# A change to a kernel

A Trainium2 kernel in raw Bass for eight cores. Each change is traced through the code before it is run; then its result is given, and at the end why.

## The inputs

The reference program's inputs, by name, type and shape, before any split over the cores:

~~~text
L0_attn_x: float32 [4, 4096, 1024]
L0_attn_ln1_w: float32 [1024]
L0_attn_ln1_b: float32 [1024]
L0_attn_qkv_w: float32 [3072, 1024]
L0_attn_qkv_b: float32 [3072]
L0_attn_proj_w: float32 [1024, 1024]
L0_attn_proj_b: float32 [1024]
L0_attn_ln2_w: float32 [1024]
L0_attn_ln2_b: float32 [1024]
L0_attn_fc1_w: float32 [4096, 1024]
L0_attn_fc1_b: float32 [4096]
L0_attn_fc2_w: float32 [1024, 4096]
L0_attn_fc2_b: float32 [1024]
L0_ffn_w1: float32 [8, 1024, 512]
L0_ffn_b1: float32 [8, 512]
L0_ffn_w2: float32 [8, 512, 1024]
L0_ffn_b2: float32 [8, 1024]
L0_ffn_centroids: float32 [8, 1024]
L0_ffn_w_route: float32 [8, 1024]
L0_c: float32 [4, 1024]
L0_wmod: float32 [1024, 6144]
~~~

## The kernel

This version passes the check below. Parts that the changes do not touch are left out, as marked.

~~~python
import numpy as np
import ml_dtypes
import concourse.bass as bass
import concourse.mybir as mybir
from concourse.bass_utils import run_bass_kernel_spmd
F32 = mybir.dt.float32
BF16 = mybir.dt.bfloat16
U32 = mybir.dt.uint32
AF = mybir.ActivationFunctionType
ALU = mybir.AluOpType
AX = mybir.AxisListType
ts = bass.ts
D = 1024
TOK = 128
NT_OWN = 16
NT_EXT = 18
HEADS = 16
WIN = 384
DFF = 4096
NEXP = 8
DEXP = 512
EPS = 1e-5
NT_A = 10
CAP_A = 384
CAP_B = 256
FAR = 1e6
NT_ALL = NT_OWN + CAP_A // 128
LW = 10
# ... lines 29 to 35 left out
        self.base = 0
    def bump(self, k=1):
        self.n += k
        return (self, k)
class Emitter:
# ... lines 41 to 47 left out
    def op(self, eng, fn, inc=None):
        if inc is None:
            self.on(eng, fn)
        else:
            sem, k = inc
            self.on(eng, lambda e, f=fn, s=sem.h, kk=k: f(e).then_inc(s, kk))
class Arena:
    def __init__(self, nc, base, top):
        b0 = (base + 31) & ~31
        nbytes = ((top - b0) // 32) * 32
        big = nc.alloc_sbuf_tensor_at("arena", [128, nbytes], mybir.dt.uint8,
                                      offset=b0)
        self.views = {d: big.bitcast(d).ap() for d in (F32, BF16, U32)}
        self.base = 0
        self.top = nbytes
        self.off = 0
    def alloc(self, name, shape, dtype):
        esz = 2 if dtype == BF16 else 4
        elems = int(np.prod(shape[1:]))
        off = (self.off + 31) & ~31
        assert off + elems * esz <= self.top, (
            f"SBUF arena overflow: {name} {elems * esz}B at {off}")
        c0 = off // esz
        self.off = off + elems * esz
        return self.views[dtype][0:shape[0], c0:c0 + elems]
    def again(self, a, dtype):
        esz = 2 if a.dtype == BF16 else 4
        to = 2 if dtype == BF16 else 4
        c0 = a.offset % a.ap[0][0]
        n = a.ap[1][1]
        return self.views[dtype][0:a.ap[0][1], c0 * esz // to:(c0 + n) * esz // to]
def build_program():
    nc = bass.Bass("TRN2", target_bir_lowering=False, detect_race_conditions=False)
    def din(name, shape, dtype=F32):
        return nc.dram_tensor(name, list(shape), dtype, kind="ExternalInput").ap()
# ... lines 83 to 100 left out
    b1_fm_in = din("b1_fm_in", [128, 32])
# ... lines 102 to 110 left out
    def scr(name, shape, dtype=F32):
        return nc.dram_tensor(name, list(shape), dtype, kind="Internal").ap()
    s_h = scr("s_h", [NT_OWN, TOK, D])
    s_x1 = scr("s_x1", [NT_OWN, TOK, D])
    s_s2 = scr("s_s2", [NT_OWN, TOK, D])
    s_modrow = scr("s_modrow", [1, 4 * D])
    s_w = scr("s_w", [32, TOK, 4 * D], BF16)
    s_h2 = scr("s_h2", [NT_OWN * TOK, D], BF16)
    s_l = [scr("s_la", [NEXP * CAP_A, LW], U32),
           scr("s_lb", [NEXP * CAP_B, LW], U32)]
    y_out = nc.dram_tensor("y", [NT_ALL * TOK, D], F32, kind="ExternalOutput").ap()
# ... lines 122 to 125 left out
    ident_bf = sb("ident_bf", [128, 128], BF16)
    ident32 = sb("ident32", [128, 128], F32)
    b2_bf = sb("b2_bf", [NEXP, D], BF16)
    rw_bf = sb("rw_bf", [128, 128], BF16)
    repl = sb("repl", [128, 4 * D], F32)
# ... lines 131 to 136 left out
    def rs(i):
        return repl[:, i * D:(i + 1) * D]
    A = Arena(nc, nc.sbuf_base, nc.sbuf_top)
# ... lines 140 to 143 left out
    def bf(i):
        if i < 4:
            return pairs_ps[i // 2].ap()[:, (i % 2) * 512:(i % 2) * 512 + 512]
        return banks[i - 4].ap()
    def bb(i):
        if i < 4:
            return pairs_ps[i // 2].bitcast(BF16).ap()[
                :, (i % 2) * 1024:(i % 2) * 1024 + 1024]
        return banks[i - 4].bitcast(BF16).ap()
    E = Emitter()
    sem_stack = []
    def _alloc_sem(name):
        cm = nc.semaphore(name)
        h = cm.__enter__()
        sem_stack.append(cm)
        return Sem(h)
# ... lines 160 to 167 left out
    def barrier():
        for eng in ENGS:
            E.op(eng, lambda e: e.drain(), inc=BAR.bump())
        tgt = BAR.n
        for eng in ENGS:
            E.wait(eng, BAR, tgt)
    ES = {e: _alloc_sem(f"ev_{e}") for e in ("tensor", "vector", "scalar",
                                             "gpsimd")}
    had = {}
    def need(eng, *toks):
        for tk in toks:
            if tk is None or had.get((eng, id(tk[0])), 0) >= tk[1]:
                continue
            had[(eng, id(tk[0]))] = tk[1]
            E.wait(eng, tk[0], tk[1])
    def run(eng, fn, *toks):
        need(eng, *toks)
        E.op(eng, fn, inc=ES[eng].bump())
        return (ES[eng], ES[eng].n)
    def quiet(eng, fn, *toks):
        need(eng, *toks)
        E.on(eng, fn)
    def move(eng, dst, src, sem, *toks):
        need(eng, *toks)
        E.op(eng, lambda e: e.dma_start(dst, src), inc=sem.bump(16))
        return (sem, sem.n)
    def mms(out, pairs, *toks):
        n = len(pairs)
        for i, (l, r) in enumerate(pairs):
            fn = (lambda e, l=l, r=r, i=i: e.matmul(
                out, l, r, start=(i == 0), stop=(i == n - 1)))
            if i < n - 1:
                quiet("tensor", fn, *(toks if i == 0 else ()))
        return run("tensor", fn, *(toks if n == 1 else ()))
    def transposes(dst, src, n, *toks):
        for c in range(n):
            fn = (lambda e, c=c: e.transpose(
                dst[:, ts(c, 128)], src[:, ts(c, 128)], ident_bf[:, :]))
            if c < n - 1:
                quiet("tensor", fn, *(toks if c == 0 else ()))
        return run("tensor", fn, *(toks if n == 1 else ()))
# ... lines 209 to 217 left out
    def v3(a, n):
        return a.rearrange("p (c w) -> p c w", c=n)
# ... lines 220 to 222 left out
    A.off = A.base
# ... lines 224 to 229 left out
    A.off = off_k
    wmod_a = A.alloc("wmod_a", [128, 8 * 2048], BF16)
    A.off = off_k2
# ... lines 233 to 239 left out
    A.off = off_h
# ... lines 241 to 243 left out
    A.off = off_p
# ... lines 245 to 272 left out
    wm3 = v3(wmod_a, 8)
# ... lines 274 to 281 left out
    T_cast = {}
    def narrow(i, sem):
# ... lines 284 to 289 left out
        T_cast[i] = move("gpsimd", v3(s_w[i], 4 if i % 2 else 8), src, sem)
    dsem = {n: _alloc_sem(f"d_{n}") for n in (
# ... lines 292 to 295 left out
    T_c = move("sync", cfm[:, :], c_fm[:, :], dsem["c"])
    T_ln1 = move("scalar", lnfm[:, :], ln1_fm[:, :], dsem["ln1"])
    T_qkbin = move("scalar", qkb[:, :], qkvb_fm[:, :], dsem["qkb"])
    T_id = move("scalar", ident_bf[:, :], ident_bf_in[:, :], dsem["id"])
    T_xl, T_a, T_hst, T_hrdy, T_tr = {}, {}, {}, {}, {}
    def load_x(e):
        T_xl[e] = move("sync", xr[e % 3][:, :], x_ext[ts(e, 128), :],
                       dsem[f"x{e % 3}"], T_a.get(e - 3), T_hst.get(e - 3))
    for e_ in range(3):
        load_x(e_)
    move("sync", wr_st[:, :], wroute_fm[:, :], dsem["cen"])
    T_cen = move("sync", cent[:, :], cent_in[:, :], dsem["cen"])
    T_ln2 = move("sync", lnfm2[:, :], ln2_fm[:, :], dsem["ln2"])
    T_fb = move("sync", fc1b_fm[:, :], fc1b_fm_in[:, :], dsem["fb"])
    T_i32 = move("sync", ident32[:, :], ident32_in[:, :], dsem["i32"])
    T_wm = [move("gpsimd", wm3[:, 2 * i:2 * i + 2, :],
                 wmod_s[:, 2 * i:2 * i + 2, 0:2048], dsem[f"wm{i}"])
# ... lines 313 to 315 left out
    for nm in ("K", "V", "Q"):
        T_w[nm] = move("gpsimd", wq3[:, :, COL[nm]:COL[nm] + 1024],
                       wqkv_s[:, :, COL[nm]:COL[nm] + 1024], dsem["w" + nm])
    T_wp = move("gpsimd", wp3, wproj_s, dsem["wP"])
    T_pb = move("gpsimd", projb_bf[0:1, :], projb_row[0:1, :], dsem["pb"])
    T_mk = move("gpsimd", mask_bf[0:1, :], maskrow[0:1, :], dsem["mk"])
    T_b2 = move("gpsimd", b2_bf[:, :], b2_in[:, :], dsem["b2"])
    T_mq, T_mld, T_mrow = {}, {}, {}
    wq4 = v3(wmod_q, 8)
    def load_mod(i):
        T_mld[i] = move("gpsimd", wq4, wmod_s[:, :, 2048 + 256 * i:2304 + 256 * i],
                        dsem["wq"], T_mq.get(i - 1))
    load_mod(0)
    for i in range(4):
        narrow(i, dsem[f"c{i}"])
# ... lines 331 to 337 left out
    for k in range(8):
        for n in range(4):
            fn = (lambda e, k=k, n=n: e.matmul(
# ... lines 341 to 369 left out
    def ln_parts(e):
        x = xr[e % 3]
        sx, sh = stx[e % 2], sth[e % 2]
# ... lines 373 to 384 left out
        def p4():
            if 1 <= e <= 16:
                T_hst[e] = move("sync", s_h[e - 1, :, :], x[:, :],
                                dsem[f"sh{e % 3}"], T_hrdy[e])
# ... lines 389 to 411 left out
    def qk_unit(g, kind, m):
        t0 = 4 * g
        nt = min(4, NT_EXT - t0)
        lo, hi = 0, nt
        if kind == "Q":
            lo, hi = max(1, t0) - t0, min(17, t0 + nt) - t0
# ... lines 418 to 421 left out
        tk = mms(bf(FB[i])[:, 0:n],
                 [(wq3[:, k, c:c + 128], aT3[g % 2][:, k, lo * 128:hi * 128])
                  for k in range(8)], fdone[i], T_ws[kind],
                 *[T_aT[t0 + j] for j in range(lo, hi)])
        def evac():
            ring, dst = (8, qT3) if kind == "Q" else (12, kT3)
            p0 = ((t0 + lo) % ring) * 128
            fdone[i] = run("scalar", lambda en: en.activation(
                dst[:, m, p0:p0 + n], bf(FB[i])[:, 0:n], AF.Identity,
                bias=qkb[:, c // 128:c // 128 + 1],
# ... lines 432 to 438 left out
        tk = mms(bf(FB[i])[:, :],
                 [(aT3[g % 2][:, k, ts(e % 4, 128)],
                   wq3[:, k, 2048 + n * 512:2048 + n * 512 + 512])
                  for k in range(8)], fdone[i], T_ws["V"], T_aT[e])
# ... lines 443 to 457 left out
    def s_pair(p):
        e, pl = pr(p)
        toks = [T_ex.get(p - 2), T_Q[(e // 4, pl)]]
# ... lines 461 to 468 left out
        for hh in range(2):
            r = slice(hh * 64, hh * 64 + 64)
            b = bf((p % 2) * 2 + hh)
            for j, a, n in runs_:
                last = (hh == 1 and j + n == 3 and masked is None)
                fn = (lambda en, r=r, b=b, j=j, a=a, n=n: en.matmul(
# ... lines 475 to 482 left out
        if masked is not None:
            for hh in range(2):
                b = bf((p % 2) * 2 + hh)
                fn = (lambda en, b=b: en.matmul(
# ... lines 487 to 493 left out
    def softmax_pair(p):
# ... lines 495 to 499 left out
        for hh in range(2):
            T_ex[p] = run("scalar", lambda en, hh=hh: en.activation(
                Pb[p % 2][:, hh * WIN:(hh + 1) * WIN],
                bf((p % 2) * 2 + hh)[:, 0:WIN], AF.Exp,
                bias=nmax[p % 2][:, hh:hh + 1],
# ... lines 505 to 511 left out
    def pv_pair(p):
        e, pl = pr(p)
        toks = [T_cp[p]] + [T_V[(e - 1 + j, pl // 4)] for j in range(3)]
        if pl % 4 == 0:
            toks.append(T_oe.get((p - 4) // 4))
        for hh in range(2):
            hd = 2 * pl + hh
            for j in range(3):
                fn = (lambda en, hh=hh, hd=hd, j=j: en.matmul(
# ... lines 521 to 547 left out
    def proj_unit(e, n):
# ... lines 549 to 551 left out
        tk = mms(bf(FB[i])[:, :],
                 [(aoT[e % 2][:, ts(k, 128)], wp3[:, k, ts(n, 512)])
                  for k in range(8)]
                 + [(ones_bf[0:1, 0:128], c1_bf[0:1, ts(n, 512)])],
                 fdone[i], T_aoT[e], T_wp, T_c1s["c1"])
        if n == 1:
            T_pj[e] = tk
        def evac():
# ... lines 560 to 562 left out
            if n == 1:
                T_x1st[t] = move("sync", s_x1[t, :, :], h2[t % 2][:, :],
                                 dsem[f"s1{t % 2}"], T_x1[t])
        return evac
    def load_h(t):
        T_h2l[t] = move("sync", h2[t % 2][:, :], s_h[t, :, :],
                        dsem[f"h{t % 2}"], T_hst[t + 1], T_x1st.get(t - 2),
# ... lines 570 to 609 left out
        tk = mms(bf(FB[i])[0:1, :],
                 [(vb_bf[:, k:k + 1], wp3[:, k, ts(n, 512)]) for k in range(8)]
                 + [(ones_bf[0:1, 0:1], projb_bf[0:1, ts(n, 512)])],
                 T_c1s["vb"], T_wp, T_pb, T_ones, fdone[i])
# ... lines 614 to 620 left out
    tk = run("scalar", lambda e: e.activation(
        cssq[0:8, :], cent[0:8, :], AF.Square, accum_out=css[0:8, 0:1]), T_cen)
    tk = run("gpsimd", lambda e: e.tensor_scalar(
        css[0:8, 1:2], css[0:8, 0:1], 1e-24, None, ALU.max), tk)
    tk = run("gpsimd", lambda e: e.tensor_tensor(
        css[0:8, 0:1], css[0:8, 1:2], nhalf[0:8, :], ALU.pow), tk, T_nhalf)
    T_cn = run("vector", lambda e: e.tensor_scalar(
        cnorm_bf[0:8, :], cent[0:8, :], css[0:8, 0:1], None, ALU.mult), tk)
    def router_unit():
        i = fcnt[0] % 2
        fcnt[0] += 1
        for c in range(8):
            tk2 = run("tensor", lambda e, c=c: e.transpose(
# ... lines 634 to 640 left out
        tk = run("vector", lambda e: e.scalar_tensor_tensor(
            tmp, g, -1.0, g, ALU.mult, ALU.max), tok)
        tk = run("vector", lambda e: e.tensor_scalar(
            tmp, tmp, 0.25, None, ALU.max), tk)
        tk = run("vector", lambda e: e.tensor_scalar(
            g, g, 0.0, 2.0, ALU.is_ge, ALU.mult), tk)
        return run("vector", lambda e: e.scalar_tensor_tensor(
            g, g, -1.0, tmp, ALU.add, ALU.mult), tk)
    def mod_unit(i):
# ... lines 650 to 658 left out
        def evac():
            tk = fdone[fi] = run("scalar", lambda e: e.activation(
                g, bf(FB[fi])[0:1, 0:256], AF.Identity,
                bias=1.0 if j == 2 else 0.0), T_mq[i], T_mrow.get(i - 1))
            if j in (0, 3):
                tk = clamp(g, mrow[0:1, 256:512], tk)
            T_mrow[i] = move("sync", s_modrow[0:1, ts(i, 256)], g, dsem["mr"], tk)
# ... lines 666 to 669 left out
    for h in range(2):
        move("scalar", s_l[h][:, :], (spare_a, spare_b)[h][:, :], dsem["z"])
    def fill(k):
# ... lines 673 to 675 left out
        move("scalar", x, src, dsem["z"], T_z)
    off_a = A.off
    A.off = A.base
    wfc1_bf = A.alloc("wfc1_bf", [128, 8 * DFF], BF16)
    wfc2_bf = A.alloc("wfc2_bf", [128, 32 * D], BF16)
    x1r = [A.alloc(f"x1r{i}", [128, D], F32) for i in range(4)]
    zb = A.alloc("zb", [128, D], BF16)
    zT = [A.alloc(f"zT{i}", [128, 8 * 256], BF16) for i in range(2)]
    off_z = A.off
    lg_all = A.alloc("lg_all", [128, NT_OWN * 8], F32)
    mk_all = A.alloc("mk_all", [128, NT_OWN * 16], F32)
    vm_all = A.alloc("vm_all", [128, NT_OWN * 8], F32)
    idx_all = A.alloc("idx_all", [128, NT_OWN * 2], U32)
    macc = [A.alloc(f"macc{i}", [128, 8], BF16) for i in range(2)]
    base_c = A.alloc("base_c", [128, 16], F32)
    onesq = A.alloc("onesq", [128, 128], BF16)
    off_r = A.off
    xres = [A.alloc(f"xres{i}", [128, D], F32) for i in range(2)]
# ... lines 694 to 705 left out
    past = A.alloc("past", [128, 8], F32)
    prod = A.alloc("prod", [128, 16], F32)
    pick = A.alloc("pick", [128, 2], F32)
    garg = [A.alloc(f"garg{i}", [128, 16], F32) for i in range(2)]
# ... lines 710 to 721 stand in the diff
        for h in range(2):
            reg = e.alloc_register(f"bound{h}")
            e.reg_mov(reg, NEXP * CAP[h] - 1)
            bound[h] = e.snap(reg)
# ... lines 726 to 738 stand in the diff
        T_m1[t] = move("sync", x1r[t % 4][:, :], s_x1[t, :, :],
                       msem[f"x{t % 4}"], T_s2st.get(t - 4), T_u.get(t - 4),
                       *toks)
    def load_res(t):
        T_res[t] = move("sync", xres[t % 2][:, :], x_ext[ts(t + 1, 128), :],
# ... lines 744 to 750 stand in the diff
                     [(wf1[:, 8 * q + k, ts(m % 4, 128)], lnb2_bf[:, k:k + 1])
                      for k in range(8)], T_f1[q], T_lnb2, T_b1s.get(q - 1), tok)
        T_b1s[q] = run("vector", lambda e: e.tensor_tensor(
            fc1b_fm[:, 4 * q:4 * q + 4], bf(b)[:, 64 + 4 * q:68 + 4 * q],
# ... lines 755 to 759 left out
    def prep_parts(t, *toks):
        x, st, g = x1r[t % 4], stz[t % 4], t // 2
        tk = {}
        def p1():
            tk["s"] = ln_stats(x, st, T_m1[t])
            tk["r"] = ln_rstd(st, st[:, 14:15], tk["s"])
        def p2():
            T_zb[t] = run("vector", lambda en: en.tensor_scalar(
                zb[:, :], x[:, :], st[:, 12:13], st[:, 14:15],
# ... lines 769 to 777 stand in the diff
    def z_unit(t):
        i = fcnt[0] % 2
        fcnt[0] += 1
        T_zt[t] = transposes(bb(FB[i]), zb, 8, T_zb[t], fdone[i])
# ... lines 782 to 791 left out
    T_f1, T_f2 = {}, {}
    A.off = off_a
# ... lines 794 to 805 left out
    for p in range(0, NP + 6):
# ... lines 807 to 840 left out
        if p % 8 == 6 and p // 8 < 16:
            if p // 8 >= 4:
                narrow(p // 8, dsem[f"c{p // 8}"])
        if 113 <= p < 119:
            assert not queue and not lnq
            q = p - 113
            T_f1[q] = move("sync", wqkv_bf[:, ts(q, 4096)], s_w[2 * q],
                           dsem[f"f1{q}"], T_cast[2 * q], T_qkvdone)
# ... lines 849 to 857 left out
        if p == 128:
            for q in range(3):
                T_f2[q] = move("sync", kT[:, ts(q, 4096)], s_w[2 * q + 1],
                               msem[f"f2{q}"], T_cast[2 * q + 1], T_S[NP - 1])
# ... lines 862 to 879 left out
        if p < NP:
            t_pair(p)
        if 0 <= p - 1 < NP:
            pv_pair(p - 1)
# ... lines 884 to 889 stand in the diff
                           msem[f"f2{q}"], T_cast[2 * q + 1])
        if q == 3:
            T_row = [move("sync", rs(i), wide(j), msem[f"r{i}"])
                     for i, j in ((0, 2), (1, 1), (2, 0))]
            T_tri = move("sync", tri[:, :], tri_in[:, :], msem["tr"])
            T_ti = move("sync", ent[:, :], ent_in[:, :], msem["ti"])
            T_bc = move("sync", base_c[:, :], base_in[:, :], msem["bc"])
        if q in (3, 4):
            T_f1[q + 3] = move("sync", wfc1_bf[:, ts(q + 3, 4096)],
                               s_w[2 * q + 6], msem[f"f1{q + 3}"],
                               T_cast[2 * q + 6])
# ... lines 901 to 907 stand in the diff
        g, m = divmod(mu, 32)
        b = 2 + mu % 2
        T_mu1[mu] = mms(bf(b)[:, 0:256],
                        [(wf1[:, m // 4 * 8 + k, ts(m % 4, 128)], zT3[g % 2][:, k, :])
                         for k in range(8)], T_ge.get(mu - 2),
                        T_zTe[2 * g], T_zTe[2 * g + 1], T_w1s[m // 4])
        T_ge[mu] = run("scalar", lambda e: e.activation(
            tT[mu % 4][:, :], bf(b)[:, 0:256], AF.Gelu,
            bias=fc1b_fm[:, m:m + 1]), T_mu1[mu], T_2.get(mu - 4),
# ... lines 917 to 935 left out
    def take_out(g):
        for lt in range(2):
            t = 2 * g + lt
            for n in range(2):
                T_pa[(t, n)] = run("vector", lambda e, lt=lt, n=n, t=t:
                                   e.tensor_tensor(
                                       x1r[t % 4][:, ts(n, 512)],
                                       bf(4 + 2 * lt + n)[:, :],
                                       x1r[t % 4][:, ts(n, 512)], ALU.add),
                                   T_2o[t], T_zb[t])
    def out_parts(t):
# ... lines 947 to 961 stand in the diff
            tk["s"] = ln_stats(y, st, T_s2[t])
            tk["r"] = ln_rstd(st, st[:, 14:15], tk["s"])
# ... lines 964 to 977 stand in the diff
    def route_parts(t):
        hb, rn, h = h2b[t % 2], rin[t % 2], 0 if t < NT_A else 1
        lg = lg_all[:, ts(t, 8)]
        vm = vm_all[:, ts(t, 8)]
        mk = mk_all[:, ts(t, 16)]
        ga = garg[t % 2]
        tk = {}
        def p1():
# ... lines 986 to 994 stand in the diff
            tk["rn"] = run("gpsimd", lambda e: e.tensor_tensor(
                rn[:, 2:3], rn[:, 1:2], nhalf[:, :], ALU.pow), tk["x"], T_nhalf)
        def p3():
            T_lg[t] = mms(bf(1)[:, 0:16],
# ... lines 999 to 1032 left out
        def p6():
# ... lines 1034 to 1052 left out
                idx_all[:, ts(t, 2)], pick[:, :], -1.0, pick[:, :], ALU.mult,
                ALU.max), tk["s"])
            tk["g1"] = run("vector", lambda e: e.tensor_scalar(
                ent32[:, t * LW + 2:(t + 1) * LW], ga[:, 0:8], 0.5, 0.5, ALU.mult,
                ALU.add), tk["th"], T_ti)
# ... lines 1058 to 1064 stand in the diff
                    ent[:, ts(t, LW)], None, bounds_check=bound[h],
# ... lines 1066 to 1071 stand in the diff
            fold(mu // 4 + 1)
        if mu < 256:
            fc1(mu)
        if mu >= 2:
            fc2(mu - 2)
# ... lines 1077 to 1264 stand in the diff
    E.streams = {e: [] for e in ENGS}
    barrier()
    A.off = off_e
    hrow = [A.alloc(f"hrow{i}", [128, D], BF16) for i in range(2)]
    hTd = A.alloc("hTd", [128, D], BF16)
# ... lines 1270 to 1273 left out
    gx = [A.alloc(f"gx{i}", [128, 8 * NT_OWN], F32) for i in range(2)]
    gs = A.alloc("gs", [128, 2 * NT_OWN], F32)
    gTb = A.alloc("gTb", [8, NT_OWN * TOK], BF16)
    assert A.off <= off_z
# ... lines 1278 to 1285 stand in the diff
                                            [0, 8]])
    va = vm_all[:, :]
    v0 = bass.AP(va.tensor, va.offset, [[va.ap[0][0], 128], [8, 16]])
    v1 = bass.AP(va.tensor, va.offset + 1, [[va.ap[0][0], 128], [8, 16]])
    l3, x3, m3 = v3(lg_all, 16), v3(gx[0], 16), v3(gx[1], 16)
    tk = run("vector", lambda e: e.tensor_tensor(x3, l3, over(v0), ALU.subtract))
    tk = run("scalar", lambda e: e.activation(gx[0][:, :], gx[0][:, :], AF.Exp),
             tk)
    tk2 = run("vector", lambda e: e.tensor_tensor(m3, l3, over(v1), ALU.is_ge))
    tk = run("vector", lambda e: e.tensor_tensor(
        gx[0][:, :], gx[0][:, :], gx[1][:, :], ALU.mult), tk, tk2)
    tk = run("vector", lambda e: e.reduce_sum(gs[:, 0:16], x3, axis=AX.X), tk)
    tk = run("vector", lambda e: e.reciprocal(gs[:, 16:32], gs[:, 0:16]), tk)
# ... lines 1299 to 1302 left out
        tk = run("tensor", lambda e, t=t: e.transpose(
            bf(0)[0:8, 0:128], gx[0][:, ts(t, 8)], ident32[:, :]), T_gd, prev,
            T_i32)
# ... lines 1306 to 1310 left out
    for t in range(NT_OWN):
        tk = move("sync", hrow[t % 2][:, :], s_h2[ts(t, 128), :], fsem[f"h{t % 2}"],
                  f_tt.get(t - 2))
        T_sd = move("sync", sd[:, :], s_s2[t, :, :], fsem["s"], f_ost.get(t - 1))
# ... lines 1315 to 1317 left out
        for ex in range(NEXP):
# ... lines 1319 to 1338 left out
            f_e[(t, ex)] = tk
        for nn in range(2):
            f_o[t] = run("tensor", lambda e, nn=nn, t=t: e.matmul(
                bf(4 + nn)[:, :], gTb[0:8, ts(t, 128)], b2_bf[0:8, ts(nn, 512)],
# ... lines 1343 to 1349 stand in the diff
        f_ost[t] = move("sync", y_out[ts(t, 128), :], yd[:, :], fsem["o"], tk)
    need("sync", f_ost[NT_OWN - 1])
    general = E.streams
    E.streams = usual
# ... lines 1354 to 1360 stand in the diff
            with e.If_ne(reg, 0):
                for f in general[eng]:
                    f(e)
        E.on(eng, fn)
    for eng in ENGS:
        last_part(eng)
    return finalize()
def _stage_inputs(inputs):
# ... lines 1369 to 1375 stand in the diff
    ent[:, :, 0:2] = (np.arange(128)[:, None] + 128 * np.arange(16))[:, :, None]
    x = np.asarray(inputs["L0_attn_x"], f32)
    c = np.asarray(inputs["L0_c"], f32)
    shared = {
# ... lines 1380 to 1418 left out
    for core in range(8):
# ... lines 1420 to 1449 left out
    for core in range(8):
# ... lines 1451 to 1455 left out
~~~

## The check

Each version is built for the chip and then run in the instruction-level simulator with its race detector on. The run must end, and the outputs must be finite and agree with the reference within bounds. A version can fail by a data race, a semaphore race, a deadlock, NaN or inf, wrong values, a read of memory that it has not written, or a refusal by the build. The simulator fills memory that was never written with NaN and refuses most reads of bytes that still belong to an earlier tile.

## Change 1, to the kernel above

~~~diff
--- before.py
+++ after.py
@@ -710,12 +710,35 @@
     wf1 = v3(wfc1_bf, 64)
     wf2 = v3(wfc2_bf, 32)
     zT3 = [v3(z, 8) for z in zT]
+    lst = [A.alloc("lst0", [128, 8 * 3 * LW], U32),
+           A.alloc("lst1", [128, 8 * 2 * LW], U32)]
+    lst32 = [A.again(l, F32) for l in lst]
+    sel_bf = A.alloc("sel_bf", [8, 8 * 128], BF16)
+    b1fm = A.alloc("b1fm", [128, 32], F32)
+    nsel = A.alloc("nsel", [128, 32], F32)
+    cnt = A.alloc("cnt", [128, 16], F32)
+    bad = A.alloc("bad", [128, 4], F32)
+    bad_bf = A.alloc("bad_bf", [128, 1], BF16)
+    flag = A.alloc("flag", [1, 1], U32)
+    hT = A.alloc("hT", [128, 4 * CAP_A], BF16)
+    A.off = A.base + 2 * 65536
+    off_e = A.off
+    xs = [A.again(x1r[0], BF16)[:, 0:D], A.again(x1r[0], BF16)[:, D:2 * D],
+          A.again(x1r[1], BF16)[:, 0:D], A.again(x1r[1], BF16)[:, D:2 * D],
+          zT[1][:, 0:D], zT[1][:, D:2 * D]]
+    A.off += 4 * 4096
+    xT = A.alloc("xT", [128, 8 * CAP_A], BF16)
+    yo = [xres[0], xres[1], x1r[2], x1r[3], rs(3)]
+    w13 = v3(wfc1_bf, 64)
+    w23 = v3(wfc2_bf, 32)
+    xT3 = v3(xT, 8)
+    hT3 = v3(hT, 4)
     msem = {n: _alloc_sem(f"m_{n}") for n in (
         [f"f1{i}" for i in range(8)] + [f"f2{i}" for i in range(8)]
         + [f"c{i}" for i in range(16, 32)] + ["f2b", "tr", "bc", "ti", "r0", "r1", "r2"]
         + [f"x{i}" for i in range(4)] + [f"r{i}x" for i in range(2)]
-        + [f"s{i}" for i in range(4)] + ["sh0", "sh1"]
-        + [f"g{i}" for i in range(4)])}
+        + [f"s{i}" for i in range(8)] + [f"sh{i}" for i in range(4)]
+        + [f"g{i}" for i in range(8)])}
     CAP = (CAP_A, CAP_B)
     bound = {}
     def set_bounds(e):
@@ -726,13 +749,14 @@
         reg = e.alloc_register("bound2")
         e.reg_mov(reg, NT_ALL * TOK - 1)
         bound[2] = e.snap(reg)
-        reg = e.alloc_register("bound3")
-        e.reg_mov(reg, NT_OWN * TOK - 1)
-        bound[3] = e.snap(reg)
+        for h, hi in ((0, NT_A), (1, NT_OWN)):
+            reg = e.alloc_register(f"bound{3 + h}")
+            e.reg_mov(reg, hi * TOK - 1)
+            bound[3 + h] = e.snap(reg)
     E.on("gpsimd", set_bounds)
     def wide(j):
         return bass.AP(s_modrow.tensor, j * D, [[0, 128], [1, D]])
-    T_m1, T_res, T_s2, T_s2st, T_u, T_h2 = {}, {}, {}, {}, {}, {}
+    T_s2m, T_m1, T_res, T_s2, T_s2st, T_u, T_h2 = {}, {}, {}, {}, {}, {}, {}
     T_h2st, T_sc2, T_h2t, T_h2e, T_sq, T_lg = {}, {}, {}, {}, {}, {}
     T_lgd, T_pos, T_posd, T_msk, T_idx, T_macc = {}, {}, {}, {}, {}, {}
     def load_x1(t, *toks):
@@ -744,7 +768,7 @@
                         msem[f"r{t % 2}x"], T_s2.get(t - 2))
     T_zt, T_zTe, T_zb, T_mu1, T_ge, T_2, T_2o, T_pa = {}, {}, {}, {}, {}, {}, {}, {}
     T_w1s, T_b1s = {}, {}
-    bk0 = [None]
+    last = {0: None, 1: None}
     def fold(q, b=1, tok=None):
         for m in range(4 * q, 4 * q + 4):
             tk = mms(bf(b)[:, 64 + m:65 + m],
@@ -769,9 +793,9 @@
                 ALU.subtract, ALU.mult), tk["r"], tk["s"], T_zt.get(t - 1),
                 *toks)
         def p3():
-            T_zt[t] = transposes(bb(0), zb, 8, T_zb[t], bk0[0])
+            T_zt[t] = transposes(bb(0), zb, 8, T_zb[t], last[0])
         def p4():
-            bk0[0] = T_zTe[t] = run("vector", lambda en: en.tensor_copy(
+            last[0] = T_zTe[t] = run("vector", lambda en: en.tensor_copy(
                 zT3[g % 2][:, :, ts(t % 2, 128)], v3(bb(0), 8)),
                 T_zt[t], T_mu1.get((g - 1) * 32 - 1))
         return [p1, p2, p3, p4]
@@ -884,6 +908,10 @@
     for n in ("s10", "s11", "sh0", "sh1", "sh2", "mr", "z"):
         need("sync", (dsem[n], dsem[n].n))
     barrier()
+    esem = {n: _alloc_sem(f"e_{n}") for n in (
+        [f"w1{i}" for i in range(8)] + [f"w2{i}" for i in range(8)]
+        + ["b1", "gb", "la", "lb"] + [f"xs{i}" for i in range(6)]
+        + [f"yo{i}" for i in range(5)])}
     for q in range(8):
         if q not in T_f2:
             T_f2[q] = move("sync", wfc2_bf[:, ts(q, 4096)], s_w[2 * q + 1],
@@ -901,7 +929,13 @@
     for t in (0, 1):
         load_res(t)
     T_f2b = move("gpsimd", fc2b_bf[0:1, :], fc2b_row[0:1, :], msem["f2b"])
+    T_b1 = move("gpsimd", b1fm[:, :], b1_fm_in[:, :], esem["b1"])
     T_onesq = run("vector", lambda e: e.memset(onesq[:, :], 1.0))
+    for e_ in range(NEXP):
+        c = ident_bf[0:8, e_:e_ + 1]
+        T_sel = run("vector", lambda e, e_=e_, c=c: e.tensor_copy(
+            sel_bf[0:8, ts(e_, 128)],
+            bass.AP(c.tensor, c.offset, [[c.ap[0][0], 8], [0, 128]])), T_id)
     for i in range(2):
         T_macc[i] = run("vector", lambda e, i=i: e.memset(macc[i][:, :], 0.0))
     def fc1(mu):
@@ -947,15 +981,15 @@
         y, st, hb = x1r[t % 4], sty_[t % 2], h2b[t % 2]
         tk = {}
         def p1():
-            tk["a"] = run("vector", lambda e: e.tensor_tensor(
+            T_s2m[t] = run("vector", lambda e: e.tensor_tensor(
                 y[:, :], y[:, :], rs(2), ALU.mult), T_pa[(t, 1)], T_row[2])
         def p2():
             T_s2[t] = run("vector", lambda e: e.tensor_tensor(
-                y[:, :], y[:, :], xres[t % 2][:, :], ALU.add), tk["a"],
+                y[:, :], y[:, :], xres[t % 2][:, :], ALU.add), T_s2m[t],
                 T_res[t])
-            move("sync", s_s2[t, :, :], y[:, :], msem[f"s{t % 4}"], T_s2[t])
+            move("sync", s_s2[t, :, :], y[:, :], msem[f"s{t % 4 + (4 if t >= NT_A else 0)}"], T_s2[t])
             T_s2st[t] = move("sync", y_out[ts(t, 128), :], y[:, :],
-                             msem[f"s{t % 4}"], T_s2[t])
+                             msem[f"s{t % 4 + (4 if t >= NT_A else 0)}"], T_s2[t])
             if t + 2 < NT_OWN:
                 load_res(t + 2)
         def p3():
@@ -964,14 +998,14 @@
         def p4():
             T_u[t] = run("vector", lambda e: e.scalar_tensor_tensor(
                 rs(3), y[:, :], st[:, 12:13], rs(0), ALU.subtract, ALU.mult),
-                tk["s"], T_row[0])
+                tk["s"], T_row[0], T_h2.get(t - 1))
         def p5():
             T_h2[t] = run("vector", lambda e: e.scalar_tensor_tensor(
                 hb[:, :], rs(3), st[:, 14:15], rs(1), ALU.mult, ALU.add),
                 T_u[t], tk["r"], T_row[1], T_h2st.get(t - 2),
                 T_h2t.get(t - 2), T_sq.get(t - 2))
             T_h2st[t] = move("sync", s_h2[ts(t, 128), :], hb[:, :],
-                             msem[f"sh{t % 2}"], T_h2[t])
+                             msem[f"sh{t % 2 + (2 if t >= NT_A else 0)}"], T_h2[t])
             if t + 4 < NT_OWN:
                 load_x1(t + 4)
         return [p1, p2, p3, p4, p5]
@@ -986,9 +1020,9 @@
             T_sq[t] = run("scalar", lambda e: e.activation(
                 sqj[:, :], hb[:, :], AF.Square, accum_out=rn[:, 0:1]), T_h2[t],
                 T_sq.get(t - 1))
-            T_h2t[t] = transposes(bb(0), hb, 8, T_h2[t], bk0[0])
+            T_h2t[t] = transposes(bb(0), hb, 8, T_h2[t], last[0])
         def p2():
-            bk0[0] = T_h2e[t] = run("vector", lambda e: e.tensor_copy(
+            last[0] = T_h2e[t] = run("vector", lambda e: e.tensor_copy(
                 h2T[:, :], bb(0)[:, :]), T_h2t[t], T_lg.get(t - 1))
             tk["x"] = run("gpsimd", lambda e: e.tensor_scalar(
                 rn[:, 1:2], rn[:, 0:1], 1e-24, None, ALU.max), T_sq[t])
@@ -1058,7 +1092,7 @@
             T_sc2[t] = []
             for j in range(2):
                 need("gpsimd", T_idx[t], tk["g1"])
-                sem = msem[f"g{2 * (t % 2) + j}"]
+                sem = msem[f"g{4 * h + 2 * (t % 2) + j}"]
                 E.op("gpsimd", lambda e, j=j: e.indirect_dma_start(
                     s_l[h][:, :], bass.IndirectOffsetOnAxis(
                         ap=idx_all[:, 2 * t + j:2 * t + j + 1], axis=0),
@@ -1066,6 +1100,147 @@
                     oob_is_err=False), inc=sem.bump(16))
                 T_sc2[t].append((sem, sem.n))
         return [p1, p2, p3, p4, p5, p6]
+    NTL, W = (3, 2), 128
+    ITEMS = [(h, e) for h in range(2) for e in range(NEXP)]
+    NI = len(ITEMS)
+    TILES = [(i, j) for i, (h, e) in enumerate(ITEMS) for j in range(NTL[h])]
+    nxt = {i: [n for n, x in enumerate(TILES) if x[0] == i] for i in range(NI)}
+    first = {i: nxt[i][0] for i in range(NI)}
+    T_e1, T_e2, T_l = {}, {}, {}
+    T_xsl, T_xt, T_xe, X_f1, T_g, X_f2, T_fv, T_add = (
+        {}, {}, {}, {}, {}, {}, {}, {})
+    GB = rs(2)
+    T_gb = []
+    two = [False]
+    def load_expert(i):
+        T_e1[i] = move("sync", wfc1_bf[:, ts(i, 4096)], s_w[16 + 2 * i],
+                       esem[f"w1{i}"], T_cast[16 + 2 * i], T_mu1[227 + 4 * i])
+        T_e2[i] = move("sync", wfc2_bf[:, ts(i, 4096)], s_w[17 + 2 * i],
+                       esem[f"w2{i}"], T_cast[17 + 2 * i], T_2[227 + 4 * i],
+                       T_2o.get(NT_OWN - 1) if i == 7 else None)
+    def load_list(h):
+        lo, hi = (0, NT_A) if h == 0 else (NT_A, NT_OWN)
+        sc = [tk for t in range(max(lo, hi - 2), hi) for tk in T_sc2[t]]
+        T_l[h] = move("sync", v3(lst[h], 8),
+                      s_l[h].rearrange("(e p j) c -> p e (j c)", e=8, j=NTL[h]),
+                      esem[("la", "lb")[h]], *sc)
+    def entry(n):
+        i, j = TILES[n]
+        h, ex = ITEMS[i]
+        return h, ex, (ex * NTL[h] + j) * LW, W
+    def load_xs(n):
+        h, ex, c, w = entry(n)
+        hi = (NT_A, NT_OWN)[h]
+        need("gpsimd", T_l[h], T_xt.get(n - 6), T_h2st[hi - 2], T_h2st[hi - 1])
+        if n < 4:
+            need("gpsimd", T_u[12 + n // 2], T_s2st[12 + n // 2])
+        elif n < 6:
+            need("gpsimd", T_mu1[255])
+        sem = esem[f"xs{n % 6}"]
+        E.op("gpsimd", lambda e: e.indirect_dma_start(
+            xs[n % 6][0:w, :], None, s_h2[0:hi * TOK, :], bass.IndirectOffsetOnAxis(
+                ap=lst[h][0:w, c:c + 1], axis=0),
+            bounds_check=bound[3 + h], oob_is_err=True), inc=sem.bump(16))
+        T_xsl[n] = (sem, sem.n)
+    def turn(n):
+        i, j = TILES[n]
+        h, ex, c, w = entry(n)
+        def one(k):
+            bk = n % 2 if two[0] else 0
+            b = bb(bk)
+            fn = (lambda e: e.transpose(
+                b[:, k * w:(k + 1) * w], xs[n % 6][0:w, ts(k, 128)],
+                ident_bf[0:w, 0:w]))
+            if k < 7:
+                quiet("tensor", fn, T_xsl[n], last[bk], T_id)
+                return
+            T_xt[n] = run("tensor", fn)
+            last[bk] = T_xe[n] = run("scalar", lambda e: e.activation(
+                xT3[:, :, ts(j, w)], v3(b[:, 0:8 * w], 8), AF.Copy), T_xt[n],
+                X_f1.get((i - 1, 3)), T_mu1[223], T_zt[NT_OWN - 1])
+            if 6 <= n + 6 < len(TILES):
+                load_xs(n + 6)
+        fs = [lambda k=k: one(k) for k in range(8)]
+        return fs if two[0] else fs + [lambda: None] * 3
+    def first_mm(i, m):
+        h, ex = ITEMS[i]
+        w, nt = CAP[h], NTL[h]
+        u = 4 * i + m
+        X_f1[(i, m)] = mms(bf(2 + u % 2)[:, 0:w],
+                           [(w13[:, ex * 8 + k, ts(m, 128)], xT3[:, k, 0:w])
+                            for k in range(8)],
+                           T_g.get(u - 2), T_e1[ex],
+                           T_ge[254 + u] if u < 2 else None,
+                           *[T_xe[first[i] + j] for j in range(nt)])
+        T_g[u] = run("scalar", lambda e: e.activation(
+            hT3[:, m, 0:w], bf(2 + u % 2)[:, 0:w], AF.Gelu,
+            bias=b1fm[:, 4 * ex + m:4 * ex + m + 1]), X_f1[(i, m)], T_b1,
+            X_f2.get(first[i] - 1))
+    def second_mm(n, deal):
+        i, j = TILES[n]
+        h, ex, c, w = entry(n)
+        b = 4 + 2 * (n % 2)
+        cg = c + 2 + ex
+        free = ((T_s2[14],), (T_s2[15],), (T_u.get(14), T_s2st[14]),
+                (T_u.get(15), T_s2st[15]), (T_h2.get(15),))[n] if n < 5 else (
+                    T_add[n - 5],)
+        for nn in range(2):
+            ml = [(hT3[:, m, ts(j, w)], w23[:, ex * 4 + m, ts(nn, 512)])
+                  for m in range(4)]
+            ml.append((sel_bf[0:8, ex * 128:ex * 128 + w],
+                       b2_bf[0:8, ts(nn, 512)]))
+            for m, (l, r) in enumerate(ml):
+                fn = (lambda e, nn=nn, l=l, r=r, m=m: e.matmul(
+                    bf(b + nn)[0:w, :], l, r, start=(m == 0), stop=(m == 4)))
+                toks = (T_fv.get(n - 2), T_g[4 * i + 3], T_e2[ex], T_sel, T_b2,
+                        T_pa[(14 + n, nn)] if n < 2 else None)
+                if m < 4:
+                    quiet("tensor", fn, *toks)
+                else:
+                    X_f2[n] = run("tensor", fn)
+                deal()
+            T_fv[n] = run("vector", lambda e, nn=nn: e.scalar_tensor_tensor(
+                yo[n % 5][0:w, ts(nn, 512)], bf(b + nn)[0:w, :],
+                lst32[h][0:w, cg:cg + 1], GB[0:w, ts(nn, 512)], ALU.mult,
+                ALU.mult), X_f2[n], T_l[h], T_gb[0], *free)
+        before = [T_add[k] for k in nxt.get(i - 1, ())]
+        hi = (NT_A, NT_OWN)[h]
+        need("gpsimd", T_fv[n], *before, *[T_s2st[t] for t in range(hi - 4, hi)])
+        sem = esem[f"yo{n % 5}"]
+        E.op("gpsimd", lambda e: e.indirect_dma_start(
+            y_out[:, :], bass.IndirectOffsetOnAxis(
+                ap=lst[h][0:w, c + 1:c + 2], axis=0),
+            yo[n % 5][0:w, :], None, bounds_check=bound[2], oob_is_err=True,
+            compute_op=ALU.add), inc=sem.bump(16))
+        T_add[n] = (sem, sem.n)
+    T_flag = []
+    def flagged():
+        tk = run("vector", lambda e: e.reduce_sum(nsel[:, :], v3(mk_all, 32),
+                                                  axis=AX.X))
+        T_n = run("vector", lambda e: e.tensor_reduce(
+            bad[:, 0:1], nsel[:, :], AX.X, ALU.max), tk)
+        for h in range(2):
+            tk = run("tensor", lambda e, h=h: e.matmul(
+                bf(1)[:, ts(h, 8)], onesq[:, :], macc[h][:, :], start=True,
+                stop=True))
+        for h in range(2):
+            tk2 = run("vector", lambda e, h=h: e.tensor_scalar(
+                cnt[:, ts(h, 8)], bf(1)[:, ts(h, 8)], float(CAP[h]) - 1.0, None,
+                ALU.subtract), tk)
+        T_cnt = tk2
+        tk = run("vector", lambda e: e.tensor_reduce(
+            bad[:, 1:2], cnt[:, :], AX.X, ALU.max), tk2)
+        tk = run("vector", lambda e: e.tensor_reduce(
+            bad[:, 2:3], bad[:, 0:2], AX.X, ALU.max), tk, T_n)
+        tk = run("vector", lambda e: e.tensor_scalar(
+            bad_bf[:, :], bad[:, 2:3], 1.5, None, ALU.is_ge), tk)
+        tk = run("tensor", lambda e: e.matmul(
+            bf(1)[0:1, 16:17], bad_bf[:, :], onesq[:, 0:1], start=True, stop=True),
+            tk)
+        last[1] = run("vector", lambda e: e.tensor_copy(flag[0:1, :],
+                                                       bf(1)[0:1, 16:17]), tk)
+        T_flag.append(last[1])
+        two[0] = True
     chores = [f for t in (2, 3) for f in prep_parts(t)]
     for mu in range(256 + 2):
         if mu % 4 == 1 and mu // 4 < 7 and mu // 4 + 1 not in T_w1s:
@@ -1077,188 +1252,64 @@
             g, m = divmod(mu - 2, 32)
             if m == 31:
                 take_out(g)
-                for t in (2 * g, 2 * g + 1):
-                    chores += out_parts(t)
-                if g + 2 < 8:
-                    for t in (2 * g + 4, 2 * g + 5):
-                        chores += prep_parts(t)
-                for t in (2 * g, 2 * g + 1):
-                    chores += route_parts(t)
+                if g < 7:
+                    for t in (2 * g, 2 * g + 1):
+                        chores += out_parts(t)
+                    if g + 2 < 8:
+                        for t in (2 * g + 4, 2 * g + 5):
+                            chores += prep_parts(t)
+                    for t in (2 * g, 2 * g + 1):
+                        chores += route_parts(t)
+                if g == 6:
+                    chores[10:10] = [lambda: [load_xs(n) for n in range(3)]]
+                    chores += [lambda n=n: [f() for f in turn(n)]
+                               for n in range(3)]
         if mu % 12 == 6 and mu // 12 < 16:
             narrow(16 + mu // 12, msem[f"c{16 + mu // 12}"])
+        if mu == 222:
+            load_list(0)
+        if mu >= 232 and mu % 4 == 0:
+            load_expert((mu - 232) // 4)
         if chores and mu % 32 >= 2:
             chores.pop(0)()
-    esem = {n: _alloc_sem(f"e_{n}") for n in (
-        [f"w1{i}" for i in range(8)] + [f"w2{i}" for i in range(8)]
-        + ["b1", "gb", "la", "lb"] + [f"xs{i}" for i in range(8)]
-        + [f"yo{i}" for i in range(5)])}
-    T_e1, T_e2 = {}, {}
-    def load_expert(i):
-        T_e1[i] = move("sync", wfc1_bf[:, ts(i, 4096)], s_w[16 + 2 * i],
-                       esem[f"w1{i}"], T_cast[16 + 2 * i], T_mu1[255])
-        T_e2[i] = move("sync", wfc2_bf[:, ts(i, 4096)], s_w[17 + 2 * i],
-                       esem[f"w2{i}"], T_cast[17 + 2 * i], T_2o[NT_OWN - 1])
-    load_expert(0)
-    load_expert(1)
-    for i, f in enumerate(chores):
-        if i == 10:
-            for e_ in range(2, NEXP):
-                load_expert(e_)
-        f()
-    for n in ["sh0", "sh1"] + [f"s{i}" for i in range(4)]:
-        need("gpsimd", (msem[n], msem[n].n))
-    for n in [f"g{i}" for i in range(4)]:
-        need("gpsimd", (msem[n], msem[n].n))
-    barrier()
-    A.off = A.base
-    w1_bf = A.alloc("w1_bf", [128, NEXP * 8 * DEXP], BF16)
-    w2_bf = A.alloc("w2_bf", [128, NEXP * 4 * D], BF16)
-    off_e = A.off
-    xs = [A.alloc(f"xs{i}", [128, D], BF16) for i in range(8)]
-    xT = A.alloc("xT", [128, 8 * 512], BF16)
-    assert A.off <= off_z
-    A.off = off_r
-    hT = A.alloc("hT", [128, 4 * 512], BF16)
-    yo = [A.alloc(f"yo{i}", [128, D], F32) for i in range(5)]
-    off_f = A.off
-    sel_bf = A.alloc("sel_bf", [8, 8 * 128], BF16)
-    b1fm = A.alloc("b1fm", [128, 32], F32)
-    lst = [A.alloc("lst0", [128, 8 * 3 * LW], U32),
-           A.alloc("lst1", [128, 8 * 2 * LW], U32)]
-    lst32 = [A.again(l, F32) for l in lst]
-    nsel = A.alloc("nsel", [128, 32], F32)
-    cnt = A.alloc("cnt", [128, 16], F32)
-    bad = A.alloc("bad", [128, 4], F32)
-    bad_bf = A.alloc("bad_bf", [128, 1], BF16)
-    flag = A.alloc("flag", [1, 1], U32)
-    w13 = v3(w1_bf, 64)
-    w23 = v3(w2_bf, 32)
-    xT3 = v3(xT, 8)
-    hT3 = v3(hT, 4)
-    NTL, W = (3, 2), 128
-    ITEMS = [(h, e) for h in range(2) for e in range(NEXP)]
-    TILES = [(i, j) for i, (h, e) in enumerate(ITEMS) for j in range(NTL[h])]
-    first = {}
-    for n, (i, j) in enumerate(TILES):
-        first.setdefault(i, n)
-    T_xsl, T_xt, T_xe, T_f1, T_g, T_f2, T_fv, T_add = (
-        {}, {}, {}, {}, {}, {}, {}, {})
-    T_l = [move("scalar", v3(lst[h], 8),
-                s_l[h].rearrange("(e p j) c -> p e (j c)", e=8, j=NTL[h]),
-                esem[("la", "lb")[h]]) for h in range(2)]
-    def entry(n):
-        i, j = TILES[n]
-        h, ex = ITEMS[i]
-        return h, ex, (ex * NTL[h] + j) * LW, W
-    def load_xs(n):
-        h, ex, c, w = entry(n)
-        need("gpsimd", T_l[h], T_xt.get(n - 8))
-        sem = esem[f"xs{n % 8}"]
-        E.op("gpsimd", lambda e: e.indirect_dma_start(
-            xs[n % 8][0:w, :], None, s_h2[:, :], bass.IndirectOffsetOnAxis(
-                ap=lst[h][0:w, c:c + 1], axis=0),
-            bounds_check=bound[3], oob_is_err=True), inc=sem.bump(16))
-        T_xsl[n] = (sem, sem.n)
-    for n in range(3):
+    assert not chores
+    load_expert(7)
+    o, r = [out_parts(t) for t in (14, 15)], [route_parts(t) for t in (14, 15)]
+    for k in range(2):
+        o[0][k]()
+        o[1][k]()
+        if k == 0:
+            T_gb.append(move("scalar", GB, wide(3), esem["gb"], T_s2m[15]))
+    for n in range(3, 6):
         load_xs(n)
-    T_b1 = move("gpsimd", b1fm[:, :], b1_fm_in[:, :], esem["b1"])
-    T_gb = move("gpsimd", rs(0), wide(3), esem["gb"])
-    for n in range(3, 8):
-        load_xs(n)
-    for e_ in range(NEXP):
-        c = ident_bf[0:8, e_:e_ + 1]
-        T_sel = run("vector", lambda e, e_=e_, c=c: e.tensor_copy(
-            sel_bf[0:8, ts(e_, 128)],
-            bass.AP(c.tensor, c.offset, [[c.ap[0][0], 8], [0, 128]])))
-    tk = run("vector", lambda e: e.reduce_sum(nsel[:, :], v3(mk_all, 32),
-                                              axis=AX.X))
-    T_n = run("vector", lambda e: e.tensor_reduce(
-        bad[:, 0:1], nsel[:, :], AX.X, ALU.max), tk)
-    for h in range(2):
-        tk = run("tensor", lambda e, h=h: e.matmul(
-            bf(3)[:, ts(h, 8)], onesq[:, :], macc[h][:, :], start=True,
-            stop=True))
-    for h in range(2):
-        tk2 = run("vector", lambda e, h=h: e.tensor_scalar(
-            cnt[:, ts(h, 8)], bf(3)[:, ts(h, 8)], float(CAP[h]) - 1.0, None,
-            ALU.subtract), tk)
-    T_cnt = tk2
-    tk = run("vector", lambda e: e.tensor_reduce(
-        bad[:, 1:2], cnt[:, :], AX.X, ALU.max), tk2)
-    tk = run("vector", lambda e: e.tensor_reduce(
-        bad[:, 2:3], bad[:, 0:2], AX.X, ALU.max), tk, T_n)
-    tk = run("vector", lambda e: e.tensor_scalar(
-        bad_bf[:, :], bad[:, 2:3], 1.5, None, ALU.is_ge), tk)
-    tk = run("tensor", lambda e: e.matmul(
-        bf(3)[0:1, 16:17], bad_bf[:, :], onesq[:, 0:1], start=True, stop=True),
-        tk)
-    T_flag = run("vector", lambda e: e.tensor_copy(flag[0:1, :],
-                                                   bf(3)[0:1, 16:17]), tk)
-    def turn(n):
-        i, j = TILES[n]
-        h, ex, c, w = entry(n)
-        b = bb(n % 2)
-        for k in range(8):
-            fn = (lambda e, k=k: e.transpose(
-                b[:, k * w:(k + 1) * w], xs[n % 8][0:w, ts(k, 128)],
-                ident_bf[0:w, 0:w]))
-            if k < 7:
-                quiet("tensor", fn, T_xsl[n], T_xe.get(n - 2), T_id)
-        T_xt[n] = run("tensor", fn)
-        T_xe[n] = run("scalar", lambda e: e.activation(
-            xT3[:, :, ts(j, w)], v3(b[:, 0:8 * w], 8), AF.Copy), T_xt[n],
-            T_f1.get((i - 1, 3)))
-        if n + 8 < len(TILES):
-            load_xs(n + 8)
-    def first_mm(i, m):
-        h, ex = ITEMS[i]
-        w, nt = CAP[h], NTL[h]
-        u = 4 * i + m
-        T_f1[(i, m)] = mms(bf(2 + u % 2)[:, 0:w],
-                           [(w13[:, ex * 8 + k, ts(m, 128)], xT3[:, k, 0:w])
-                            for k in range(8)],
-                           T_g.get(u - 2), T_e1[ex], T_flag,
-                           *[T_xe[first[i] + j] for j in range(nt)])
-        T_g[u] = run("scalar", lambda e: e.activation(
-            hT3[:, m, 0:w], bf(2 + u % 2)[:, 0:w], AF.Gelu,
-            bias=b1fm[:, 4 * ex + m:4 * ex + m + 1]), T_f1[(i, m)], T_b1,
-            T_f2.get(first[i] - 1))
-    def second_mm(n):
-        i, j = TILES[n]
-        h, ex, c, w = entry(n)
-        b = 4 + 2 * (n % 2)
-        cg = c + 2 + ex
-        for nn in range(2):
-            T_f2[n] = mms(bf(b + nn)[0:w, :],
-                          [(hT3[:, m, ts(j, w)],
-                            w23[:, ex * 4 + m, ts(nn, 512)]) for m in range(4)]
-                          + [(sel_bf[0:8, ex * 128:ex * 128 + w],
-                              b2_bf[0:8, ts(nn, 512)])],
-                          T_fv.get(n - 2), T_g[4 * i + 3], T_e2[ex], T_sel)
-            T_fv[n] = run("vector", lambda e, nn=nn: e.scalar_tensor_tensor(
-                yo[n % 5][0:w, ts(nn, 512)], bf(b + nn)[0:w, :],
-                lst32[h][0:w, cg:cg + 1], rs(0)[0:w, ts(nn, 512)], ALU.mult,
-                ALU.mult), T_f2[n], T_add.get(n - 5), T_l[h], T_gb)
-        before = [T_add[k] for k in nxt.get(i - 1, ())]
-        need("gpsimd", T_fv[n], *before)
-        sem = esem[f"yo{n % 5}"]
-        E.op("gpsimd", lambda e: e.indirect_dma_start(
-            y_out[:, :], bass.IndirectOffsetOnAxis(
-                ap=lst[h][0:w, c + 1:c + 2], axis=0),
-            yo[n % 5][0:w, :], None, bounds_check=bound[2], oob_is_err=True,
-            compute_op=ALU.add), inc=sem.bump(16))
-        T_add[n] = (sem, sem.n)
-    NI = len(ITEMS)
-    nxt = {i: [n for n, x in enumerate(TILES) if x[0] == i] for i in range(NI)}
-    for n in nxt[0]:
-        turn(n)
+    o[0][2]()
+    o[1][2]()
+    late = [o[0][3], o[0][4], o[1][3], o[1][4], r[0][0], r[0][1], r[1][0], r[0][2],
+            r[1][1], r[0][3], r[0][4], r[0][5], r[1][2], r[1][3], r[1][4], r[1][5]]
+    def some(k=1):
+        for f in late[:k]:
+            f()
+        del late[:k]
     for i in range(NI):
+        if i == 4:
+            assert not late
+            load_list(1)
+            flagged()
         for m in range(4):
             first_mm(i, m)
-        for n in nxt.get(i + 1, ()):
-            turn(n)
+            if i:
+                some()
+        fs = [f for n in nxt.get(i + 1, ()) for f in turn(n)]
+        total, given = 10 * len(nxt[i]), [0, 0]
+        def deal():
+            given[0] += 1
+            to = min(len(fs), -(-len(fs) * given[0] // (total - 5)))
+            while given[1] < to:
+                fs[given[1]]()
+                given[1] += 1
         for n in nxt[i]:
-            second_mm(n)
+            second_mm(n, deal)
+            some(1 if i else 2)
     for i in range(5):
         need("gpsimd", (esem[f"yo{i}"], esem[f"yo{i}"].n))
     usual, known = E.streams, dict(had)
@@ -1278,8 +1329,8 @@
     A.off = off_r
     yd = A.alloc("yd", [128, D], F32)
     sd = A.alloc("sd", [128, D], F32)
-    assert A.off <= off_f
-    fsem = {n: _alloc_sem(f"f_{n}") for n in ("b1", "h0", "h1", "s", "o")}
+    fsem = dict(zip(("b1", "h0", "h1", "s", "o"),
+                    [dsem[n] for n in ("wm0", "wm1", "wm2", "wm3", "wK")]))
     T_fb1 = move("gpsimd", b1r[0:1, :], b1_row[0:1, :], fsem["b1"])
     def over(a):
         return bass.AP(a.tensor, a.offset, [[a.ap[0][0], 128], [a.ap[1][0], 16],
@@ -1343,7 +1394,7 @@
                 start=False, stop=True))
         for nn in range(2):
             tok_y = run("vector", lambda e, nn=nn: e.tensor_tensor(
-                yd[:, ts(nn, 512)], bf(4 + nn)[:, :], rs(0)[:, ts(nn, 512)],
+                yd[:, ts(nn, 512)], bf(4 + nn)[:, :], GB[:, ts(nn, 512)],
                 ALU.mult), f_o[t], f_ost.get(t - 1))
         tk = run("vector", lambda e: e.tensor_tensor(
             yd[:, :], yd[:, :], sd[:, :], ALU.add), tok_y, T_sd)
@@ -1354,7 +1405,7 @@
     had.clear()
     had.update(known)
     def last_part(eng):
-        need(eng, T_flag)
+        need(eng, T_flag[0])
         def fn(e):
             reg = e.alloc_register(f"flag_{eng}")
             e.reg_load(reg, flag[0:1, 0:1])
@@ -1369,7 +1420,7 @@
     f32 = np.float32
     def spare(n, cap):
         out = np.zeros((n, LW), np.uint32)
-        out[:, 0] = np.arange(n) % (NT_OWN * TOK)
+        out[:, 0] = np.arange(n) % (NT_A * TOK)
         out[:, 1] = NT_OWN * TOK + np.arange(n) % cap
         return out
     ent = np.zeros((128, 16, LW), np.uint32)
~~~

### Trace

1. Hunks in order.
- 710: `lst`, `sel_bf`, `b1fm`, `nsel`, `cnt`, `bad`, `flag`, `hT` follow `garg`. `xs` aliases `x1r[0..1]` and `zT[1]`, `xT` sits after `x1r`, and `yo` aliases `xres`, `x1r[2..3]`, `rs(3)`. `msem` gains s4-7, sh2-3, g4-7.
- 726: gather bounds 1279 and 2047.
- 744, 769, 986: `bk0` becomes `last[bank]`.
- 884, 901: `esem`, the `b1fm` load and the `sel_bf` fill come earlier.
- 947, 964, 1058: `T_s2m`; `T_u` waits `T_h2[t-1]`; store and scatter semaphores split at t=10.
- 1066, 1077: expert phase merged into the fc loop, barrier removed, `flagged` moved to bank 1.
- 1278 onward: `fsem` reuses `dsem`, `GB = rs(2)`, spare rows taken modulo 1280.

2. Chore count. Groups 0-5 add 10+8+12=30 chores against 30 pops per 32 trips, so the list is empty at mu=225. Group 6 adds 10+1+12+3=26, popped at mu 226-251: `load_xs(0..2)` at 236, `turn(0..2)` at 249-251. `assert not chores` holds.

3. Aliases, each against its last reader.
- `xT` is 8·384·2=6144 B at `off_e`+16384, exactly `zb` (2048) plus `zT[0]` (4096). `T_xe` waits `T_zt[15]` and `T_mu1[223]`, the last trip of g=6.
- `xs[0,1]` is tile 12's buffer and waits `T_u[12], T_s2st[12]`; `xs[2,3]` waits the same for 13. s4 and s5 carry one tile each, so the value 32 means both stores landed.
- `xs[4,5]` waits `T_mu1[255]`.
- `load_xs(6..8)` precede `load_xs(3..5)` but use slots 0-2 behind `T_xt[0..2]`.
- `yo`: n=0,1 wait `T_s2[14]`, `T_s2[15]`. Could `.get` return None for n=2-4? `some(2)` after n=0 emits `T_u[14]`, `T_h2[14]`, and after n=1 `T_u[15]`, `T_h2[15]`. All exist in time.
- `GB` is loaded after `T_s2m[15]`, the last vector read of `rs(2)`; `T_fv` waits `T_gb[0]`.

4. Weights. `load_expert(i)` runs at mu=232+4i for i=0..6, and 7 after the loop. In g=7, chunk i of `wf1` is read by mu 224+4i..227+4i, so `T_mu1[227+4i]` is its last reader. `fc2(227)` was emitted at mu=229. The last cast, `T_cast[31]`, is issued at mu=186. The body of `fc2`, which sets `T_2`, is left out.

5. Waits lost with the barrier: sh, s and g totals, and the drain. The Trainium skill, DMA: Bandwidth & Descriptors, warns that a shared semaphore can be met by a later DMA's increments, so each replacement is checked here for being a final count.
- `load_list(0)` at mu=222 waits `T_sc2[8], T_sc2[9]`. Tiles from 10 use g4-7, so these are the totals of g0-3. `load_list(1)` waits tiles 14 and 15, the totals of g4-7.
- Gathers wait `T_h2st[8,9]` (totals of sh0, sh1) or `[14,15]` (sh2, sh3). Spare indices stay below 1280, inside both bounds and in rows already waited for.
- Scatter-adds wait `T_s2st[6..9]`, final on s2, s3, s0, s1, or `[12..15]`, final on s4-7. s6 holds tiles 10 and 14; `load_x1(14)` consumes the value 32 before tile 14's stores exist.
- Do the h=0 adds meet the stores of tiles 10-15? List 0 names rows below 1280 and spare rows from 2048; those stores cover 1280-2047. The rows are disjoint. Experts stay chained through `before`.

6. Bank 0, shared by `turn` and route p1/p2. While `two` is false, `fs` has 33 entries and `to = ceil(33·given/25)`: 14 after the first tile, 27 after the second, 33 from given=25. A turn is therefore half written (k=0-2, then k=0-4) at the first two `some` calls of an item. Does a route transpose land there?
- i=0: after n=0 come `o[0][3], o[0][4]`; after n=1 `o[1][3], o[1][4]`; after n=2, all turns finished, `r[0][0], r[0][1]`.
- i=1: the `first_mm` slots take `r[1][0], r[0][2], r[1][1], r[0][3]`, before any turn starts. The half-written points take `r[0][4]` and `r[0][5]`.
- i=2: `r[1][3..5]` empty `late`.
The printed `bb(0)` users all fall outside an open turn. `r[0][0]` waits `last[0]=T_xe[5]`, and `turn(6)` waits `T_h2e[15]`. `r[1][1]` rewrites `h2T` after `T_lg[14]`, emitted one slot earlier. Route p4 and p5 are left out.

7. Banks 2-7. u=0 writes bank 2 after `T_ge[254]`, u=1 bank 3 after `T_ge[255]`. n=0,1 write bank 4+2n+nn after `T_pa[(14+n, nn)]`, the reader of that same bank; later tiles wait `T_fv[n-2]`. The dealt transposes go to banks 0 and 1, and the Trainium skill, PSUM — Partial Sum Buffer, confines the clearing of written-bits to the output's own bank, so the open sums survive. `hT` is rewritten after `X_f2[first[i]-1]`, `xT` after `X_f1[(i-1,3)]`.

8. `flagged` carries no tokens on its first reduce or its `macc` matmuls. Is anything ordering them? The last route part is emitted at i=2, m=2. At n=11 TensorE waits `T_fv[9]`, a vector count above all route work; at i=3 it also waits `T_g` tokens above the scalar route work. That covers `macc` and the earlier readers of bank 1. VectorE then waits `X_f2[11]`, so the `mk_all` read follows the same chain. The write to column 16 waits `bad_bf`, downstream of the `cnt` reads. Tile 15 (i=5) opens bank 1 after `last[1]`; tile 16 waits `T_xe[14]`. `load_xs(24)` comes from `turn(18)` at i=5, after `T_l[1]` exists.

9. Deadlock. Every token names an instruction emitted earlier and carrying its increment, so no wait cycle forms. The last deals complete: i=7 has 16 entries over 25 steps, i=8..14 have 16 over 15.

10. New names and legality. `sel_bf` and `b1fm` are written after the barrier and read behind `T_sel` and `T_b1`. GpSimd gets no PSUM operand, and the `GB` load casts nothing, so the scalar queue may issue it. `fsem` continues from `Sem.n`, so its waits stay absolute; GpSimd has already waited the final s and sh counts before the fallback's barrier. `yd`, `sd` overlay `xres`, below `flag`.

11. Space. The new SBUF blocks add 960+640+2048+128+128+64+32+32+32+3072 = 7136 B; lines 694-705 and the arena size are left out, so no total can be formed. Semaphores change by +10−2−5 = +3 against a total that is also left out.

12. Weighing. No printed line gives a fault. The riskiest new access is the route transposes into bank 0 among the dealt turns, closed by the order of `late` and `transposes(bb(0), hb, 8, T_h2[t], last[0])`; next is the token-free start of `flagged`, closed through `T_fv.get(n - 2)`. The open risks are a build refusal over SBUF or semaphores, then a race in the omitted route parts. The version is expected to pass.

Verdict before the run: it passes the check (chance of passing: 64 in 100).

### Result

The version passed the check. It also gave the right result on a Trainium2 chip.

## Why change 1 passed

A near version failed with a data race:

~~~text
RaceCondition: Single-core race (core 0)
WRITE(repl) without proper synchronization with prior op READ(repl) which is DVE instruction #1151, but this WRITE is only synchronized with DVE instructions through #1150.
[cut]
~~~

From that version to this one:

~~~diff
--- before.py
+++ after.py
@@ -999,5 +999,5 @@
             T_u[t] = run("vector", lambda e: e.scalar_tensor_tensor(
                 rs(3), y[:, :], st[:, 12:13], rs(0), ALU.subtract, ALU.mult),
-                tk["s"], T_row[0])
+                tk["s"], T_row[0], T_h2.get(t - 1))
         def p5():
             T_h2[t] = run("vector", lambda e: e.scalar_tensor_tensor(
~~~

The most fragile place is the scratch row `rs(3)` in `repl`. p4 of `out_parts` writes it (`T_u[t]`) and p5 reads it (`T_h2[t]`), both on VectorE.

In the earlier kernel each tile's five parts were emitted in turn. Tile t's `tk["s"]` (likely a vector count; `ln_stats` is left out) came after `T_h2[t-1]`, so that wait also covered the read.

The change emits `o[1][2]()` before `late`, which opens with `o[0][3], o[0][4], o[1][3]`. Tile 15's `tk["s"]` now precedes `T_h2[14]`, and only the added `T_h2.get(t - 1)` orders tile 15's write after that read.

The near version lacks this token, and its message is a `WRITE(repl)` against a DVE `READ(repl)`. Likely #1151 is `T_h2[14]` and the write is `T_u[15]`. "Through #1150" fits `T_u[14]`, the instruction just before, which `T_h2[14]` waited on.

The rule comes from the message: a VectorE write over bytes that an earlier VectorE instruction reads needs a semaphore chain or an explicit drain between them, and queue order does not count. The Trainium skill, VectorE: DVE Perf Modes, measures a same-engine read-after-write going stale and does not say this of write-after-read. The near version on a chip: not run.

The trace in hindsight. Step 6 is loose in "the first two `some` calls of an item": from i=1 on, the `some` calls after each `first_mm` come earlier, so the half-written points are the first two calls after `second_mm`, as its own list uses them for i=1. The numbers recount, among them 26 chores, the deals 14/27/33, 7136 B and +3 semaphores. Steps 3 and 5 to 8 carried the forecast by closing the aliases and the waits lost with the barrier.

The gap is `T_h2.get(t - 1)`. Step 1 lists it, but no later step tests it. Step 3 treats `rs(3)` only as `yo[4]`, and step 12 ranks other accesses as riskiest.

Steps 4, 6, 8 and 11 rested partly on left-out lines (`fc2`, route parts, arena size). The pass settles the SBUF and semaphore doubts, and the detector reported no race in the omitted route parts.

To carry over. When a change interleaves the stages of two tiles that share one scratch buffer, recheck every write-after-read on it, within one engine too. A wait that covered the read only through emission order may now name an earlier count.
